# Rework of the expert (FFN) phase: down-projection output buffering in PSUM, order of sorted-row loads and stores, early loading of expert indices, and the hand-over back to the attention heads

A Trainium2 kernel in raw Bass, reviewed for correctness before it was run.

## The reference

~~~python
import numpy as np
import jax
import jax.numpy as jnp
def _softmax(x, axis=-1):
    return jax.nn.softmax(x, axis=axis)
def _gelu(x):
    return jax.nn.gelu(x, approximate=True)
def _silu(x):
    return jax.nn.silu(x)
def _sigmoid(x):
    return jax.nn.sigmoid(x)
def _layernorm(x, axis=-1, eps=1e-05):
    m = jnp.mean(x, axis=axis, keepdims=True)
    v = jnp.var(x, axis=axis, keepdims=True)
    return (x - m) / jnp.sqrt(v + eps)
def _scatter_add(tgt, idx, src, axis=0):
    return tgt.at[idx].add(src)
def _segment_sum(src, seg, n):
    return jax.ops.segment_sum(src, seg, n)
kernel_name = 'mk_recurrent_d1_jaxref_r4_ee35cf'
def setup_inputs(seed: int=0):
    np.random.seed(seed)
    _w = jnp.asarray
    def _L0_attn_setup():
        import jax, jax.numpy as jnp
        import numpy as np
        N_HEADS = 16
        ROPE_BASE = 10000.0
        def _rope(x):
            B, L, H, Dh = x.shape
            half = Dh // 2
            inv_freq = 1.0 / ROPE_BASE ** (jnp.arange(0, half, dtype=jnp.float32) / half)
            ang = jnp.arange(L, dtype=jnp.float32)[:, None] * inv_freq[None, :]
            cos = jnp.concatenate([jnp.cos(ang), jnp.cos(ang)], axis=-1).astype(x.dtype)
            sin = jnp.concatenate([jnp.sin(ang), jnp.sin(ang)], axis=-1).astype(x.dtype)
            cos = cos[None, :, None, :]
            sin = sin[None, :, None, :]
            x1, x2 = (x[..., :half], x[..., half:])
            rot = jnp.concatenate([-x2, x1], axis=-1)
            return x * cos + rot * sin
        key = jax.random.key(seed)
        k1, k2, k3 = jax.random.split(key, 3)
        B, L, D = (2, 512, 256)
        x = jax.random.normal(k1, (B, L, D), dtype=jnp.float32)
        w_qkv = jax.random.normal(k2, (3 * D, D), dtype=jnp.float32) * D ** (-0.5)
        w_out = jax.random.normal(k3, (D, D), dtype=jnp.float32) * D ** (-0.5)
        return {'x': x, 'w_qkv': w_qkv, 'w_out': w_out}
    _L0_attn_in = _L0_attn_setup()
    def _L0_ffn_setup():
        import jax, jax.numpy as jnp
        import numpy as np
        B, S, H, E, D = (4, 1024, 256, 8, 64)
        key = jax.random.key(seed)
        k0, k1, k2, k3, k4 = jax.random.split(key, 5)
        scale_h = 1.0 / np.sqrt(H)
        scale_d = 1.0 / np.sqrt(D)
        return {'x': jax.random.normal(k0, (B, S, H), dtype=jnp.float32), 'gate_w': jax.random.normal(k1, (E, H), dtype=jnp.float32) * scale_h, 'wg': jax.random.normal(k2, (E, H, D), dtype=jnp.float32) * scale_h, 'wu': jax.random.normal(k3, (E, H, D), dtype=jnp.float32) * scale_h, 'wd': jax.random.normal(k4, (E, D, H), dtype=jnp.float32) * scale_d}
    _L0_ffn_in = _L0_ffn_setup()
    _d = {'L0_attn_x': _L0_attn_in['x'], 'L0_attn_w_qkv': _L0_attn_in['w_qkv'], 'L0_attn_w_out': _L0_attn_in['w_out'], 'L0_ffn_gate_w': _L0_ffn_in['gate_w'], 'L0_ffn_wg': _L0_ffn_in['wg'], 'L0_ffn_wu': _L0_ffn_in['wu'], 'L0_ffn_wd': _L0_ffn_in['wd']}
    _x0 = _d['L0_attn_x']
    _d['L0_attn_x'] = jax.random.normal(jax.random.fold_in(jax.random.key(seed), 1), (2, 2048, 256), dtype=_x0.dtype)
    del _x0
    return _d
def reference(L0_attn_x, L0_attn_w_qkv, L0_attn_w_out, L0_ffn_gate_w, L0_ffn_wg, L0_ffn_wu, L0_ffn_wd):
    def _L0_attn_ref(x, w_qkv, w_out):
        import jax, jax.numpy as jnp
        import numpy as np
        N_HEADS = 16
        ROPE_BASE = 10000.0
        def _rope(x):
            B, L, H, Dh = x.shape
            half = Dh // 2
            inv_freq = 1.0 / ROPE_BASE ** (jnp.arange(0, half, dtype=jnp.float32) / half)
            ang = jnp.arange(L, dtype=jnp.float32)[:, None] * inv_freq[None, :]
            cos = jnp.concatenate([jnp.cos(ang), jnp.cos(ang)], axis=-1).astype(x.dtype)
            sin = jnp.concatenate([jnp.sin(ang), jnp.sin(ang)], axis=-1).astype(x.dtype)
            cos = cos[None, :, None, :]
            sin = sin[None, :, None, :]
            x1, x2 = (x[..., :half], x[..., half:])
            rot = jnp.concatenate([-x2, x1], axis=-1)
            return x * cos + rot * sin
        B, L, D = x.shape
        H = N_HEADS
        Dh = D // H
        qkv = jnp.einsum('bld,ed->ble', x, w_qkv)
        q, k, v = jnp.split(qkv, 3, axis=-1)
        q = q.reshape(B, L, H, Dh)
        k = k.reshape(B, L, H, Dh)
        v = v.reshape(B, L, H, Dh)
        q = _rope(q)
        k = _rope(k)
        scale = 1.0 / jnp.sqrt(jnp.asarray(Dh, dtype=x.dtype))
        scores = jnp.einsum('blhd,bmhd->bhlm', q, k) * scale
        attn = jax.nn.softmax(scores, axis=-1)
        out = jnp.einsum('bhlm,bmhd->blhd', attn, v).reshape(B, L, D)
        return jnp.einsum('bld,ed->ble', out, w_out)
    def _L0_ffn_ref(x, gate_w, wg, wu, wd):
        import jax, jax.numpy as jnp
        import numpy as np
        B, S, H, E, D = (4, 1024, 256, 8, 64)
        b, s, h = x.shape
        xf = x.reshape(-1, h)
        logits = jnp.einsum('th,eh->te', xf, gate_w)
        expert_idx = jnp.argmax(logits, axis=-1)
        onehot = jax.nn.one_hot(expert_idx, gate_w.shape[0], dtype=x.dtype)
        g = jnp.einsum('th,ehd->etd', xf, wg)
        u = jnp.einsum('th,ehd->etd', xf, wu)
        inter = jnp.square(jax.nn.relu(g)) * u
        inter = inter * onehot.T[:, :, None]
        out = jnp.einsum('etd,edh->th', inter, wd)
        return out.reshape(b, s, h)
    x = L0_attn_x
    xn = _layernorm(x, axis=-1)
    s = _L0_attn_ref(xn, L0_attn_w_qkv, L0_attn_w_out)
    g = _silu(_L0_ffn_ref(xn, L0_ffn_gate_w, L0_ffn_wg, L0_ffn_wu, L0_ffn_wd))
    x = x + s * g
    return x
_drawn_inputs = setup_inputs
def setup_inputs(seed=0):
    import zlib
    import numpy as np
    out = dict(_drawn_inputs(seed))
    spreads = {}
    factors = {}
    for name, (base, spread) in spreads.items():
        noise = np.random.default_rng([zlib.crc32(name.encode()), seed]).standard_normal(out[name].shape)
        drawn = base * np.exp(spread * noise) if base else spread * noise
        out[name] = jnp.asarray(drawn.astype(out[name].dtype))
    for name, factor in factors.items():
        out[name] = (out[name] * factor).astype(out[name].dtype)
    return out
~~~

## The kernel before

This version passed the check below.

Parts that the change does not touch are left out, as marked.

~~~python
import concourse.bass as bass
from concourse import mybir
from contextlib import ExitStack
def layer_kernel(nc, x_in, w_in, wout_in, wg_in, wu_in, wd_in, rope_in, ident_in, rank_in, out):
    F32, BF16, F32R = mybir.dt.float32, mybir.dt.bfloat16, mybir.dt.float32r
    ALU, ACT, AX = mybir.AluOpType, mybir.ActivationFunctionType, mybir.AxisListType
    B, L, D = 2, 2048, 256
    H, DH = 16, 16
    E, DE = 8, 64
    P = 128
    NT = B * L // P
    GT = 4
    NG = NT // GT
    W = GT * P
    KC = D // P
    KB = L // P
    XCUT = (0, GT, 2 * GT, 4 * GT, NT)
    LAG = 2
    HB = KB // 2
    UNITS = {t: ((t - HB - 6, 0),) for t in range(HB + 6, 2 * HB + 6)}
    late = [(q, 1) for q in range(HB)] + [(q, u) for q in range(HB, KB) for u in range(2)]
    UNITS.update({NT + LAG - 12 + i: tuple(late[2 * i:2 * i + 2]) for i in range(12)})
    NU = 2 * KB
    NF = NT + E - 1
    ZR = 3
    FG = 3
    TBS, EB, YB = (0, 5), 1, 6
    XB = 4
    XR = 3
    SC = 11
    FB = 3
    FP = 8
    NE = -(-NF // FP) * FP
    NF2 = -(-NF // 2)
    QK = 2 * D
    VG = D + E
    NPART = 2
    KR = 3 * DH
    KS = KR + NPART
    ABASE = 64
    HM = 2 * KC
    NM = NPART * HM
    NH = B * H
    QT = L // W
    SCALE = DH ** -0.5
    EPS = 1e-5
    NC = B * KC
    NR = 4
    CP = NH // 2 // NC
    LOADS = 6
    CUTS = 4
    NBB = 3
    SPIN = 4
    WARM = 20
    PVB = 3
    AB = 4
    AHEAD = KB + 6
    GROUPS = ((0, 1), (1, 2), (2, 4))
    GROUP_OF = (0, 1, 2, 2)
    ROUND = 2 * 4
# ... lines 61 to 63 left out
    with ctx:
        def sb(name, shape, dt=F32):
            return ctx.enter_context(nc.sbuf_tensor(name, shape, dt))
        def sem(name):
            return ctx.enter_context(nc.semaphore(name))
        parts_d = nc.dram_tensor("parts_d", (NPART, 2, B * D, L), F32, kind="Internal").ap()
        onum_d = nc.dram_tensor("onum_d", (B * D, L), F32, kind="Internal").ap()
        orec_d = nc.dram_tensor("orec_d", (NH, L), F32, kind="Internal").ap()
        xs_d = nc.dram_tensor("xs_d", (NF * P, D), F32, kind="Internal").ap()
        ys_d = nc.dram_tensor("ys_d", (NF * P, D), F32, kind="Internal").ap()
# ... lines 74 to 88 left out
        ARENA = 18800
# ... lines 90 to 114 left out
        GROUPS_END = at[0]
# ... lines 116 to 118 left out
        HEADS_AT = at[0]
# ... lines 120 to 171 left out
        ps = ctx.enter_context(nc.psum_tensor("ps", [P, 8, 512], F32))
# ... lines 173 to 253 left out
        PSTORES = 16 * NPART * 2
        NW = 2
        NP = NH // 2
        BENDS = (25, 89)
# ... lines 258 to 263 left out
        BANKS = banks_of_pair()
        assert BANKS[:NBB] == [BANKS[(n - NBB) % len(BANKS)] for n in range(NBB)]
        PAIR_BUSES = [BANKS.count(i) for i in range(NBB)]
        NB2 = KB // 2
        ENDT = KB // 2
        SETUP_STEPS = 7 * (len(XCUT) - 1)
# ... lines 270 to 275 left out
        LAST_BANKS = [(4, 5, 6, 7, 0, 1, 2)[n % 7] for n in range(KB * QT)]
        def last_head(pi, s):
            return isinstance(pi, int) and pi == NP - 1 and s == 1
        def prob_of(pi, s, kb):
            return prob[kb % (2 if last_head(pi, s) else len(prob))]
        def b_bank(pi, s, kb, c):
            return LAST_BANKS[kb * QT + c] if last_head(pi, s) else BANKS[place_in_pair(s, kb, c)]
        def b_before(pi, s, kb, c):
            bank = b_bank(pi, s, kb, c)
            if last_head(pi, s):
                pairs, now = (NP - 1) * BANKS.count(bank), BANKS[:KB * QT] + LAST_BANKS[:kb * QT + c]
            else:
                pairs, now = pi * PAIR_BUSES[bank], BANKS[:place_in_pair(s, kb, c)]
            return pairs + now.count(bank)
        block = ctx.enter_context(nc.Block())
        def stack_loads(eng, head, qstack, kstack, base, done, cols=slice(0, L)):
            rows = bass.ds(head * DH, DH)
            for i, (q_part, k_part) in enumerate(((0, 0), (0, 1), (1, 0))):
                at = base + i * DH
                eng.dma_start(qstack[at:at + DH, cols], parts_d[q_part, 0, rows, cols]).then_inc(done, 16)
                eng.dma_start(kstack[at:at + DH, cols], parts_d[k_part, 1, rows, cols]).then_inc(done, 16)
        @block.sync
        def _(sp):
# ... lines 299 to 305 left out
            for p in range(NT // 2):
                b, t = divmod(p, KB // 2)
                sp.wait_ge(pt_out, 2 * p + 2)
                for m in range(NPART * 2):
                    a, qk = divmod(m, 2)
                    sp.dma_start(parts_d[a, qk, b * D:(b + 1) * D, t * 2 * P:(t + 1) * 2 * P].rearrange(
                        "(c p) t -> p c t", p=P),
                        pst[p % 2][:, m * KC:(m + 1) * KC, :]).then_inc(parts_stored[p % 2], 16)
                for i in range(2 * p, min(2 * p + 2, NF // ZR)):
                    clear_rows(i)
                if p == NT // 8 - 1:
# ... lines 317 to 321 left out
                if p == NT // 4 - 1:
                    for i in range(2):
                        sp.wait_ge(parts_stored[i], PSTORES * NT // 8)
                    stack_loads(sp, 0, qs[0], ks[0], ABASE, a_loaded[0], slice(L // 2, L))
                    stack_loads(sp, 0, qs[0], ks[0], 0, loaded[0], slice(L // 2, L))
                if p == NT // 4 + 1:
                    stack_loads(sp, 1, qs[1], ks[1], ABASE, a_loaded[1])
                if p == NT // 4 + 2:
                    stack_loads(sp, 1, qs[1], ks[1], 0, loaded[1])
            def load_a(head, s):
                stack_loads(sp, head, qs[s], ks[s], ABASE, a_loaded[s])
            def load(head, s):
                stack_loads(sp, head, qs[s], ks[s], 0, loaded[s])
            def shift(head, s):
                sp.wait_ge(mrow_ready, head + 1)
                for q in range(4):
                    sp.dma_start(qs[s][KR:KS, :].rearrange("a (t q i) -> a t q i", q=4, i=32)[:, :, q, :],
                                 mrow[32 * q:32 * (q + 1), :]).then_inc(shift_loaded[s], 16)
                    if isinstance(head, int) and head == NH - 1:
                        sp.dma_start(qs[s][ABASE + KR:ABASE + KS, :].rearrange("a (t q i) -> a t q i", q=4, i=32)[:, :, q, :],
                                     mrow[32 * q:32 * (q + 1), :]).then_inc(shift_loaded[s], 16)
            def store_sums(head, s, pi):
                sp.wait_ge(o_out[s], past(pi + 1))
# ... lines 345 to 358 left out
            def load_head(head, s):
                rows, m = slice(P - 2 * DH, P - DH), NC - 1
                sp.wait_ge(o_stored[s], past(16 * QT * NP))
                sp.dma_start(onum[rows, m, :], onum_d[head * DH:(head + 1) * DH, :]).then_inc(chunk_loaded, 16)
                sp.wait_ge(rec_stored[s], past(16 * NP))
                src = orec_d[head:head + 1, :].unsqueeze(1).to_broadcast([1, DH, L])
                sp.dma_start(orec[rows, :], src).then_inc(chunk_loaded, 16)
            def load_chunk(m, p0, p1):
                rows = slice(p0 * 2 * DH, p1 * 2 * DH)
                heads = slice((m * CP + p0) * 2, (m * CP + p1) * 2)
                if m:
                    sp.wait_ge(chunk_weighed, m)
                for s in range(2):
                    sp.wait_ge(o_stored[s], past(16 * QT * (m * CP + p1)))
                sp.dma_start(onum[rows, m, :], onum_d[m * P + rows.start:m * P + rows.stop, :]).then_inc(chunk_loaded, 16)
                for s in range(2):
                    sp.wait_ge(rec_stored[s], past(16 * (m * CP + p1)))
                src = orec_d[heads, :].unsqueeze(1).to_broadcast([(p1 - p0) * 2, DH, L])
                sp.dma_start(orec[rows, :], src).then_inc(chunk_loaded, 16)
            shift(0, 0)
            for i in range(2):
# ... lines 380 to 382 left out
            def load_sorted(g):
                if g >= XR:
                    sp.wait_ge(xs_turned, (g - XR + 1) * FG)
                sp.dma_start(xs[g % XR], xs_d[g * FG * P:(g + 1) * FG * P, :].rearrange(
                    "(z p) d -> p z d", p=P)).then_inc(xs_loaded[g % XR], 16)
            def store_sorted(g):
                sp.wait_ge(y_out, (g + 1) * FG)
                sp.dma_start(ys_d[g * FG * P:(g + 1) * FG * P, :].rearrange("(z p) d -> p z d", p=P),
                             ysb[g % XR]).then_inc(y_stored[g % XR], 16)
            def load_experts():
                sp.wait_ge(won_ready, 1)
                for k in range(KC):
                    for i, src in enumerate((wg_in, wu_in)):
                        sp.dma_start(wgu[:, k, :, i * DE:(i + 1) * DE],
                                     src[:, k, :].rearrange("p (e f) -> p e f", f=DE)).then_inc(expert_weights, 16)
                for half in range(2):
                    for i in range(2):
                        rows = wd2[half * DE:(half + 1) * DE, :, :].rearrange("p (c i) d -> p c i d", i=2)
                        sp.dma_start(rows[:, :, i, :], wd_in[i * DE:(i + 1) * DE, :, :]).then_inc(expert_weights, 16)
            def experts():
                for g in range(NF // FG):
                    if g + XR < NF // FG:
                        load_sorted(g + XR)
                    store_sorted(g)
            def pair(pi, between=None):
                for s in range(2):
                    n = pi * 2 + s
                    known = isinstance(n, int)
                    if not known or n + 1 < NH:
                        shift(n + 1, 1 - s)
                    if not known or n + 3 < NH:
                        sp.wait_ge(a_scored[-1], n * KB + KB)
                        load_a(n + 3, 1 - s)
                    if between and s:
                        between()
                    if known and n == NH - 1:
                        store_last()
                        continue
                    store_sums(n, s, pi)
                    if known and n == NH - 2:
                        for i in range(2):
                            sp.wait_ge(pv_done[i], past((NH - 1) * NB2))
                        sp.dma_start(x_sb[:, 0:KB, :], x_v[:, 0:KB, :]).then_inc(x_back, 16)
                    if not known or n + 2 < NH:
                        sp.wait_ge(scored[b_bank(pi, s, KB - 1, QT - 1)], b_before(pi, s, KB - 1, QT - 1) + 1)
# ... lines 428 to 434 left out
            sp.wait_ge(rows_sorted, 16 * NT)
            for g in range(XR):
                load_sorted(g)
            pair(FB - 1, experts)
            for m in range(NC):
# ... lines 440 to 442 left out
                if m == 0:
                    for i in range(XR):
                        sp.wait_ge(y_stored[i], 16 * len(range(i, NF // FG, XR)))
                if not peeled:
                    load_chunk(m, 0, CP)
# ... lines 448 to 454 left out
        def _(act):
# ... lines 456 to 472 left out
            act.wait_ge(table_set, 1)
            nc.scalar.activation(table_in[:, 1:2], table_in[:, 0:1], ACT.Sqrt, scale=0.0)
            root(0)
            def xt_copy(n, i):
# ... lines 477 to 499 left out
            for t in range(NT):
# ... lines 501 to 506 left out
                if t < 2:
                    normal(GT + 2 * t)
                    normal(GT + 2 * t + 1)
                elif t + 2 * GT - 2 < NT:
                    normal(t + 2 * GT - 2)
                if t == 1:
                    root(2)
                if t == 2 * GT - 1:
                    root(3)
            for t in range(NT - LAG, NT):
                high_part(t)
            nc.scalar.activation(table_in[:, 2:3], table_in[:, 0:1], ACT.Exp, scale=0.0)
            for i in range(2):
                act.wait_ge(parts_stored[i], PSTORES * NT // 4)
            def sums_out(s, pi):
                act.wait_ge(pv_done[1], past(pi * KB + (s + 1) * NB2))
                act.wait_ge(spread_in[s], past(pi * 16))
                act.wait_ge(o_stored[s], past(pi * (16 * QT)))
                nc.scalar.copy(osb[s], ps[:, PVB, :]).then_inc(o_out[s], 1)
            def turned_out(i):
                act.wait_ge(xs_turned, i + 1)
                if i >= XB:
                    act.wait_ge(hid_done, i - XB + 1)
                nc.scalar.copy(xsT[i % XB], ps[:, TBS[i % 2], 0:D].rearrange("p (k t) -> p k t", k=KC)).then_inc(xs_out, 1)
            def experts():
                nc.scalar.activation(table_in[:, 1:2], table_in[:, 0:1], ACT.Silu)
                turned_out(0)
                sums_out(1, FB - 1)
                turned_out(1)
                for j in range(NF2 + 3):
                    for i in (2 * j - 6, 2 * j - 5):
                        if 0 <= i < NF:
                            act.wait_ge(y_done, i + 1)
                            g, z = divmod(i, FG)
                            if g >= XR and z == 0:
                                act.wait_ge(y_stored[g % XR], g // XR * 16)
                            nc.scalar.activation(ysb[g % XR][:, z, :], ps[:, YB + i % 2, 0:D], ACT.Silu).then_inc(y_out, 1)
                    for i in (2 * j, 2 * j + 1):
                        if i + 2 < NF:
                            turned_out(i + 2)
                        if i < NF:
                            act.wait_ge(hid_done, i + 1)
                            if i >= 2:
                                act.wait_ge(inter_ready, i - 1)
                            nc.scalar.activation(hr[i % 2], ps[:, EB + i % 2, 0:DE], ACT.Relu).then_inc(relu_done, 1)
            def exps(pi, s, first):
                for kb in range(KB):
                    slots = 2 if last_head(pi, s) and kb >= 2 else len(prob)
                    if not (isinstance(pi, int) and pi * 2 * KB + s * KB + kb < slots):
                        act.wait_ge(pv_done[kb % 2], past(pi * KB + (s * NB2 + kb // 2 + 1 - slots // 2)))
                    for c in range(QT):
                        bank = b_bank(pi, s, kb, c)
                        act.wait_ge(scored[bank], b_before(pi, s, kb, c) + 1)
                        nc.scalar.activation(prob_of(pi, s, kb)[:, c * W:(c + 1) * W], ps[:, bank, :], ACT.Exp,
                                             scale=SCALE).then_inc(exp_done[bank], 1)
                        if isinstance(pi, int) and pi == 0 and s == 0 and kb == 0 and c == 2:
                            act.wait_ge(counts_done, 1)
                            nc.scalar.copy(counts, ps[:, PVB, 0:2 * E]).then_inc(counts_out, 1)
                        if kb == 1 and c == (2 if last_head(pi, s) else 1) and not first:
                            sums_out(1 - s, pi - 1 + s)
            exps(0, 0, True)
            exps(0, 1, False)
            for pi in range(1, FB):
                for s in range(2):
                    exps(pi, s, False)
            experts()
            exps(FB, 0, True)
# ... lines 574 to 586 left out
        def _(dve):
# ... lines 588 to 613 left out
            dve.wait_ge(counters_set, 1)
            nc.vector.memset(table_in[:, 0:1], 0.0).then_inc(table_set, 1)
            for k in range(2):
                dve.wait_ge(x_loaded[k], 16)
# ... lines 618 to 690 left out
            def cut_maxima(k, head, head_slot, slot_before=None, uses=None):
# ... lines 692 to 706 left out
                elif k == 3:
                    if uses is not None:
                        dve.wait_ge(shift_loaded[slot_before], uses)
                    nc.vector.transpose(mrow, mpart).then_inc(mrow_ready, 1)
            routed = [0]
# ... lines 712 to 715 left out
            def choose():
                full = [P, NT, E]
                dve.wait_ge(rows_zeroed, 16 * (NF // ZR))
                route(nc.vector.tensor_reduce(best_l, logits, AX.X, ALU.max))
                route(nc.vector.tensor_tensor(hit, logits, best_l.unsqueeze(2).to_broadcast(full), ALU.is_equal))
# ... lines 721 to 723 left out
            def experts_of_tiles(k):
# ... lines 725 to 736 left out
                elif k == 4:
                    nc.vector.tensor_copy(expert, packed_f).then_inc(expert_ready, 1)
            base[0], count[0] = SETUP_STEPS, 0
            for k in range(CUTS):
# ... lines 741 to 768 left out
            def experts():
                for j in range(NF2 + 1):
                    for i in (2 * j, 2 * j + 1):
                        if i >= NF:
                            continue
                        dve.wait_ge(relu_done, i + 1)
                        nc.vector.tensor_tensor(hu[i % 2], hr[i % 2], ps[:, EB + i % 2, DE:2 * DE], ALU.mult).then_inc(hu_ready, 1)
                        dve.wait_ge(hu_ready, i + 1)
                        if j >= 2:
                            dve.wait_ge(inter_turned, j - 1)
                        nc.vector.tensor_tensor(inter[j % 2][:, i % 2 * DE:(i % 2 + 1) * DE], hu[i % 2], hr[i % 2],
                                                ALU.mult).then_inc(inter_ready, 1)
                    if j >= 1:
                        dve.wait_ge(inter_turned, j)
                        if j >= 3:
                            dve.wait_ge(y_done, 2 * (j - 2))
                        nc.vector.tensor_copy(interT[(j - 1) % 2], ps[:, PVB, 0:P]).then_inc(inter_out, 1)
            for pi in range(FB):
                base[0], count[0] = pi * (2 * (CUTS - 1)) + (SETUP_STEPS + CUTS - 1), 0
# ... lines 788 to 815 left out
        def _(pool):
# ... lines 817 to 824 left out
            TT = nc.gpsimd.tensor_tensor
# ... lines 826 to 888 left out
            def place(so_far):
# ... lines 890 to 897 left out
                step(nc.gpsimd.tensor_copy(pos, pos_f))
                pool.wait_ge(rows_zeroed, 16 * (NF // ZR))
                pool.wait_ge(xn_ready, NG)
            def scatter(lo, hi):
# ... lines 902 to 906 left out
            def collect(lo, hi):
                if lo == 0:
                    for i in range(XR):
                        pool.wait_ge(y_stored[i], 16 * len(range(i, NF // FG, XR)))
                    pool.wait_ge(rows_sorted, 16 * NT)
                for t in range(lo, hi):
# ... lines 913 to 922 left out
            def stage_down():
                pool.wait_ge(expert_ready, 1)
                pool.wait_ge(expert_weights, 16 * 8)
                pool.wait_ge(v_staged[1], FB + 1)
# ... lines 927 to 974 left out
        def _(pe):
# ... lines 976 to 989 left out
            def qkv(t, k):
# ... lines 991 to 997 left out
                nc.tensor.matmul(ps[:, o, :], xt, w_sb[:, k, 0:QK], start=(k == 0), stop=(k == KC - 1))
                last = nc.tensor.matmul(ps[:, o + 1, 0:VG], xt, w_sb[:, k, QK:QK + VG],
                                        start=(k == 0), stop=(k == KC - 1))
                if k == KC - 1:
                    last.then_inc(qkv_done, 1)
            def turn_q(t):
# ... lines 1004 to 1006 left out
                for q in range(HM):
                    last = nc.tensor.transpose(ps[:, 5, q * P:(q + 1) * P], rq[t % 2][:, q * P:(q + 1) * P], ident[:])
                last.then_inc(pt_done, 1)
            def score_early(n, t, u):
                if n:
                    pe.wait_ge(e_reduced, n)
                else:
                    pe.wait_ge(half_loaded, 16 * 2 * LOADS)
                if n == HB:
                    pe.wait_ge(a_loaded[0], 16 * LOADS)
                    pe.wait_ge(loaded[0], 16 * LOADS)
                for h, base in enumerate((ABASE, 0)):
                    last = nc.tensor.matmul(ps[:, 6 + h, :], qs[0][base:base + KR, t * P:(t + 1) * P].bitcast(F32R),
                                            ks[0][base:base + KR, (2 * u + h) * W:(2 * u + h + 1) * W].bitcast(F32R),
                                            start=True, stop=True)
                last.then_inc(e_scored, 1)
            def spin(n, bank):
                for _ in range(n):
                    nc.tensor.matmul(ps[:, bank, 0:D], ident[:], x_sb[:, 0, :], start=True, stop=True)
            early = [0]
            def early_score(slot, i):
# ... lines 1028 to 1032 left out
            for t in range(NT):
# ... lines 1034 to 1043 left out
                if t == NT - 1:
                    pe.wait_ge(qkv_out, NT - 1)
                    spin(1, 0)
                early_score(t, 1)
            spin(SPIN, 0)
            for t in range(NT, NT + LAG):
                early_score(t, 0)
                turn_q(t - LAG)
                early_score(t, 1)
                spin(SPIN, 0)
            def score_a(t, head_slot, tile, c):
                u = GROUP_OF[c]
                if c == GROUPS[u][0]:
                    pe.wait_ge(a_reduced[u], past(t - KB))
                ins = nc.tensor.matmul(ps[:, AB + c, :], qs[head_slot][ABASE:ABASE + KR, tile * P:(tile + 1) * P].bitcast(F32R),
                                       ks[head_slot][ABASE:ABASE + KR, c * W:(c + 1) * W].bitcast(F32R), start=True, stop=True)
                if c == GROUPS[u][1] - 1:
                    ins.then_inc(a_scored[u], 1)
            def score(pi, s, kb, c):
                bank = b_bank(pi, s, kb, c)
                pe.wait_ge(exp_done[bank], past(b_before(pi, s, kb, c)))
                if last_head(pi, s) and kb * QT + c < QT:
                    pe.wait_ge(a_reduced[GROUP_OF[c]], past(NH * KB - KB))
                at = ABASE if last_head(pi, s) and c % 2 else 0
                nc.tensor.matmul(ps[:, bank, :], ks[s][at:at + KS, kb * P:(kb + 1) * P].bitcast(F32R),
                                 qs[s][at:at + KS, c * W:(c + 1) * W].bitcast(F32R), start=True, stop=True).then_inc(scored[bank], 1)
            def weigh_values(n, lo, hi):
# ... lines 1071 to 1078 left out
                for c in range(QT):
                    last = nc.tensor.matmul(ps[32 * c:32 * (c + 1), PVB, lo:hi], vst[s][:, kb, :],
                                            prob_of(pi, s, kb)[:, c * W + lo:c * W + hi],
                                            start=(kb == 0 and lo == 0), stop=(kb == KB - 1 and hi == W))
                if hi == W:
                    last.then_inc(pv_done[kb % 2], 1)
            def weigh_behind(p, first):
# ... lines 1086 to 1088 left out
                if place == 0:
                    weigh_values(step, 0, W)
                elif place == 3:
                    weigh_values(step + 1, 0, W // 2)
                elif place == 5:
                    weigh_values(step + 1, W // 2, W)
            pe.wait_ge(pt_out, NT)
            pe.wait_ge(qkv_out, NT)
            pe.wait_ge(a_loaded[1], 16 * LOADS)
            pe.wait_ge(e_reduced, NU)
            for t in range(KB, AHEAD):
                if t == AHEAD - 1:
                    pe.wait_ge(loaded[0], 16 * LOADS)
                    pe.wait_ge(shift_loaded[0], 64)
                    for c in range(QT - 1):
                        score(0, 0, 0, c)
                for c in range(QT):
                    score_a(t, t // KB, t % KB, c)
                    if c % 2:
                        spin(1, PVB)
                if t == KB + 1:
                    spin(SPIN, PVB)
            spin(2, PVB)
            pe.wait_ge(own_ready, 1)
            nc.tensor.matmul(ps[:, PVB, 0:E], before_b[:], own_b, start=True, stop=True)
            nc.tensor.matmul(ps[:, PVB, E:2 * E], ones_b[:], own_b, start=True, stop=True).then_inc(counts_done, 1)
            pe.wait_ge(counts_out, 1)
            score(0, 0, 0, QT - 1)
            def pair(pi, last_pair, hold=False):
                for s in range(2):
                    for kb in range(KB):
                        held_back = hold and s == 1 and kb == KB - 1
                        g = pi * (2 * KB) + (s * KB + kb)
                        ahead = kb + AHEAD - KB
                        with_a = (not last_pair or (s == 0 and ahead < KB)) and not (pi == FB and s == 0 and kb == 0)
                        with_b = not (held_back or (last_pair and s == 1 and kb == KB - 1))
                        a_slot = (s + 1 + ahead // KB) % 2
                        b_slot, b_pi = (s, pi) if kb < KB - 1 else (1 - s, pi + s)
                        if with_a and ahead % KB == 0:
                            pe.wait_ge(a_loaded[a_slot], (pi + 2) * (16 * LOADS))
                        if with_b and kb == KB - 1:
                            pe.wait_ge(loaded[b_slot], (pi + 1 + s) * (16 * LOADS))
                            pe.wait_ge(shift_loaded[b_slot], (pi + 1 + s) * 64 + 64 * last_head(b_pi, b_slot))
                        first = FB * 2 * KB if pi >= FB else 0
                        for c in range(QT):
                            if with_b:
                                score(b_pi, b_slot, (kb + 1) % KB, c)
                            if with_a:
                                score_a(g + AHEAD, a_slot, ahead % KB, c)
                            if last_head(b_pi, b_slot) or last_head(pi, s):
                                if s == 1 and kb == 0 and c == QT - 2:
                                    weigh_values(g - 1, 0, W)
                                if c == QT - 1:
                                    weigh_values(g - (s == 0), 0, W)
                            elif held_back:
                                if c == 0:
                                    weigh_values(g - 1, 0, W)
                                elif c == QT - 1:
                                    open_experts()
                                    weigh_values(g, 0, W)
                            else:
                                weigh_behind((g + 1) * QT + c, first)
            def turn_sorted(i):
                g, z = divmod(i, FG)
                if z == 0:
                    pe.wait_ge(xs_loaded[g % XR], (g // XR + 1) * 16)
                if i >= 2:
                    pe.wait_ge(xs_out, i - 1)
                for k in range(KC):
                    last = nc.tensor.transpose(ps[:, TBS[i % 2], k * P:(k + 1) * P], xs[g % XR][:, z, k * P:(k + 1) * P], ident[:])
                last.then_inc(xs_turned, 1)
            which, packed = {}, {}
            def expert_of(i):
                g, z = divmod(i, FP)
                if z == 0:
                    packed[g] = pe.value_load(expert[0:1, g:g + 1], min_val=0, max_val=E ** FP - 1)
                which[i] = pe.snap(packed[g] // E ** z % E, min_val=0, max_val=E - 1)
            def open_experts():
                for c in range(QT):
                    pe.wait_ge(exp_done[b_bank(FB - 1, 1, KB - 1, c)], past(b_before(FB - 1, 1, KB - 1, c) + 1))
                pe.wait_ge(expert_ready, 1)
                expert_of(0)
                turn_sorted(0)
            def experts():
                pe.wait_ge(a_reduced[GROUP_OF[TBS[1] - AB]], past(FB * 2 * KB + AHEAD - KB))
                turn_sorted(1)
                pe.wait_ge(expert_weights, 16 * 8)
                for j in range(NF2 + 2):
                    for i in (2 * j, 2 * j + 1):
                        if i + 2 < NF:
                            turn_sorted(i + 2)
                        if i < NF:
                            pe.wait_ge(xs_out, i + 1)
                            if i >= 2:
                                pe.wait_ge(relu_done, i - 1)
                                pe.wait_ge(hu_ready, i - 1)
                            for k in range(KC):
                                last = nc.tensor.matmul(ps[:, EB + i % 2, 0:2 * DE], xsT[i % XB][:, k, :],
                                                        wgu[:, k, bass.ds(which[i], 1), :], start=(k == 0), stop=(k == KC - 1))
                            last.then_inc(hid_done, 1)
                        if i + 1 < NF:
                            expert_of(i + 1)
                    if 1 <= j <= NF2:
                        if j == 1:
                            pe.wait_ge(o_out[1], past(FB))
                        pe.wait_ge(inter_ready, min(2 * j, NF))
                        if j >= 2:
                            pe.wait_ge(inter_out, j - 1)
                        nc.tensor.transpose(ps[:, PVB, 0:P], inter[(j - 1) % 2], ident[:]).then_inc(inter_turned, 1)
                    if j >= 2:
                        if j == 2:
                            pe.wait_ge(a_reduced[GROUP_OF[YB - AB]], past(FB * 2 * KB + AHEAD - KB))
                        else:
                            pe.wait_ge(y_out, 2 * (j - 2))
                        pe.wait_ge(inter_out, j - 1)
                        for i in (2 * j - 4, 2 * j - 3):
                            if i >= NF:
                                continue
                            if i % 2:
                                pe.wait_ge(down_staged, i // 2 + 1)
                                rows, weights = slice(DE, P), down_up[i // 2 % 2][DE:P, :]
                            else:
                                rows, weights = slice(0, DE), wd2[0:DE, bass.ds(which[i], 1), :]
                            which.pop(i)
                            nc.tensor.matmul(ps[:, YB + i % 2, 0:D], interT[j % 2][rows, :], weights,
                                             start=True, stop=True).then_inc(y_done, 1)
                pe.wait_ge(inter_out, NF2)
                spin(1, PVB)
                pe.wait_ge(loaded[0], (FB + 1) * (16 * LOADS))
                pe.wait_ge(shift_loaded[0], (FB + 1) * 64)
                pe.wait_ge(xs_out, NF)
                pe.wait_ge(hu_ready, NF)
                for c in range(QT - 1):
                    score(FB, 0, 0, c)
                for c in range(QT):
                    if c == 2:
                        pe.wait_ge(y_out, NF)
                    score_a(FB * (2 * KB) + AHEAD, 1, AHEAD - KB, c)
                spin(3, PVB)
            for pi in range(FB):
                pair(pi, False, hold=(pi == FB - 1))
            experts()
            score(FB, 0, 0, QT - 1)
            for pi in range(FB, NP - 1):
                pair(pi, False)
            pair(NP - 1, True)
            for b in range(B):
                for i in range(ENDT):
                    n = b * ENDT + i
                    if n == 0:
                        pe.wait_ge(wo_loaded, 16)
                    if i == 0:
                        pe.wait_ge(chunk_weighed, KC * (b + 1))
                    if b == B - 1 and i == 0:
                        pe.wait_ge(last_stored, 16 * QT)
                    if n == 1:
                        pe.wait_ge(o_out[1], past(NP))
                        pe.wait_ge(sum_rows_ready, 1)
                        pe.wait_ge(exp_done[AB], past(LAST_BANKS.count(AB)))
                        nc.tensor.matmul(ps[:, AB, :], sum_rows[:], osb[1], start=True, stop=True).then_inc(sums_spread, 1)
                    if n == PVB:
                        pe.wait_ge(o_out[1], past(NP))
                    if n >= 4:
                        pe.wait_ge(res_ready[n % 4], n // 4)
                    for t in range(2):
                        for k in range(KC):
                            last = nc.tensor.matmul(ps[:, i % 4, t * D:(t + 1) * D],
                                                    onum[:, b * KC + k, (2 * i + t) * P:(2 * i + t + 1) * P], wo_sb[:, k, :],
                                                    start=(k == 0), stop=(k == KC - 1))
                    last.then_inc(proj_done, 1)
def kernel(L0_attn_x, L0_attn_w_qkv, L0_attn_w_out, L0_ffn_gate_w, L0_ffn_wg, L0_ffn_wu, L0_ffn_wd):
# ... lines 1260 to 1262 left out
    from concourse.bass_utils import run_bass_kernel_spmd
    def rows(a):
        return np.ascontiguousarray(a.reshape(-1, 128, a.shape[-1]).transpose(1, 0, 2))
    x = np.ascontiguousarray(L0_attn_x)
# ... lines 1267 to 1271 left out
    arrays = {
        "x": x,
        "w": rows(np.concatenate([np.asarray(L0_attn_w_qkv), np.asarray(L0_ffn_gate_w)], axis=0).T),
        "wout": rows(np.asarray(L0_attn_w_out).T),
        "wg": rows(np.asarray(L0_ffn_wg).transpose(1, 0, 2).reshape(d, e * f)),
        "wu": rows(np.asarray(L0_ffn_wu).transpose(1, 0, 2).reshape(d, e * f)),
        "wd": rows(np.asarray(L0_ffn_wd).reshape(e * f, d)),
        "rope": np.tile(rows(table), (1, x.shape[0], 1)),
        "ident": np.eye(128, dtype=np.float32),
        "rank": np.tile(np.arange(e, 0, -1, dtype=np.float32), (128, 1)),
# ... lines 1282 to 1284 left out
    for name, a in arrays.items():
        feed[f"in_{name}"] = a
        args.append(nc.dram_tensor(f"in_{name}", a.shape, mybir.dt.from_np(a.dtype), kind="ExternalInput").ap())
    args.append(nc.dram_tensor("out", x.shape, mybir.dt.float32, kind="ExternalOutput").ap())
# ... lines 1289 to 1292 left out
~~~

## The change

The change tightens the schedule of the expert phase that runs between attention pairs 2 and 3. Each down-projection result takes one 256-column half of banks 6 and 7, alternating by trip, so the tensor engine can run one trip further ahead of the Silu evacuation. Stores of expert outputs are issued two groups later than before. The packed expert words are read into registers during the preceding head, the first scores of the next head are issued before the last down projection, and the Exp table is loaded at the end of the phase.

~~~diff
--- before.py
+++ after.py
@@ -402,8 +402,11 @@
             def experts():
                 for g in range(NF // FG):
                     if g + XR < NF // FG:
                         load_sorted(g + XR)
+                    if g >= 2:
+                        store_sorted(g - 2)
+                for g in range(NF // FG - 2, NF // FG):
                     store_sorted(g)
             def pair(pi, between=None):
                 for s in range(2):
                     n = pi * 2 + s
@@ -530,26 +533,28 @@
                 nc.scalar.copy(xsT[i % XB], ps[:, TBS[i % 2], 0:D].rearrange("p (k t) -> p k t", k=KC)).then_inc(xs_out, 1)
             def experts():
                 nc.scalar.activation(table_in[:, 1:2], table_in[:, 0:1], ACT.Silu)
                 turned_out(0)
+                turned_out(1)
                 sums_out(1, FB - 1)
-                turned_out(1)
                 for j in range(NF2 + 3):
                     for i in (2 * j - 6, 2 * j - 5):
                         if 0 <= i < NF:
                             act.wait_ge(y_done, i + 1)
                             g, z = divmod(i, FG)
                             if g >= XR and z == 0:
                                 act.wait_ge(y_stored[g % XR], g // XR * 16)
-                            nc.scalar.activation(ysb[g % XR][:, z, :], ps[:, YB + i % 2, 0:D], ACT.Silu).then_inc(y_out, 1)
+                            nc.scalar.activation(ysb[g % XR][:, z, :], ps[:, YB + i % 2, i // 2 % 2 * D:(i // 2 % 2 + 1) * D],
+                                                 ACT.Silu).then_inc(y_out, 1)
                     for i in (2 * j, 2 * j + 1):
                         if i + 2 < NF:
                             turned_out(i + 2)
                         if i < NF:
                             act.wait_ge(hid_done, i + 1)
                             if i >= 2:
                                 act.wait_ge(inter_ready, i - 1)
                             nc.scalar.activation(hr[i % 2], ps[:, EB + i % 2, 0:DE], ACT.Relu).then_inc(relu_done, 1)
+                nc.scalar.activation(table_in[:, 1:2], table_in[:, 0:1], ACT.Exp)
             def exps(pi, s, first):
                 for kb in range(KB):
                     slots = 2 if last_head(pi, s) and kb >= 2 else len(prob)
                     if not (isinstance(pi, int) and pi * 2 * KB + s * KB + kb < slots):
@@ -1129,8 +1134,14 @@
                         if with_b and kb == KB - 1:
                             pe.wait_ge(loaded[b_slot], (pi + 1 + s) * (16 * LOADS))
                             pe.wait_ge(shift_loaded[b_slot], (pi + 1 + s) * 64 + 64 * last_head(b_pi, b_slot))
                         first = FB * 2 * KB if pi >= FB else 0
+                        if hold and s == 1 and 2 <= kb <= 1 + NE // FP:
+                            if kb == 2:
+                                pe.wait_ge(expert_ready, 1)
+                            load_word(kb - 2)
+                            if kb == 2:
+                                expert_of(0)
                         for c in range(QT):
                             if with_b:
                                 score(b_pi, b_slot, (kb + 1) % KB, c)
                             if with_a:
@@ -1157,19 +1168,26 @@
                 for k in range(KC):
                     last = nc.tensor.transpose(ps[:, TBS[i % 2], k * P:(k + 1) * P], xs[g % XR][:, z, k * P:(k + 1) * P], ident[:])
                 last.then_inc(xs_turned, 1)
             which, packed = {}, {}
+            def load_word(g):
+                packed[g] = pe.value_load(expert[0:1, g:g + 1], min_val=0, max_val=E ** FP - 1)
             def expert_of(i):
                 g, z = divmod(i, FP)
-                if z == 0:
-                    packed[g] = pe.value_load(expert[0:1, g:g + 1], min_val=0, max_val=E ** FP - 1)
                 which[i] = pe.snap(packed[g] // E ** z % E, min_val=0, max_val=E - 1)
             def open_experts():
                 for c in range(QT):
                     pe.wait_ge(exp_done[b_bank(FB - 1, 1, KB - 1, c)], past(b_before(FB - 1, 1, KB - 1, c) + 1))
-                pe.wait_ge(expert_ready, 1)
-                expert_of(0)
                 turn_sorted(0)
+            def open_heads():
+                pe.wait_ge(loaded[0], (FB + 1) * (16 * LOADS))
+                pe.wait_ge(shift_loaded[0], (FB + 1) * 64)
+                pe.wait_ge(xs_out, NF)
+                pe.wait_ge(hu_ready, NF)
+                for c in range(QT - 1):
+                    score(FB, 0, 0, c)
+                    if c < 2:
+                        score_a(FB * (2 * KB) + AHEAD, 1, AHEAD - KB, c)
             def experts():
                 pe.wait_ge(a_reduced[GROUP_OF[TBS[1] - AB]], past(FB * 2 * KB + AHEAD - KB))
                 turn_sorted(1)
                 pe.wait_ge(expert_weights, 16 * 8)
@@ -1194,13 +1212,15 @@
                         pe.wait_ge(inter_ready, min(2 * j, NF))
                         if j >= 2:
                             pe.wait_ge(inter_out, j - 1)
                         nc.tensor.transpose(ps[:, PVB, 0:P], inter[(j - 1) % 2], ident[:]).then_inc(inter_turned, 1)
+                    if j == NF2 + 1:
+                        open_heads()
                     if j >= 2:
                         if j == 2:
                             pe.wait_ge(a_reduced[GROUP_OF[YB - AB]], past(FB * 2 * KB + AHEAD - KB))
-                        else:
-                            pe.wait_ge(y_out, 2 * (j - 2))
+                        elif j >= 4:
+                            pe.wait_ge(y_out, 2 * (j - 3))
                         pe.wait_ge(inter_out, j - 1)
                         for i in (2 * j - 4, 2 * j - 3):
                             if i >= NF:
                                 continue
@@ -1209,21 +1229,12 @@
                                 rows, weights = slice(DE, P), down_up[i // 2 % 2][DE:P, :]
                             else:
                                 rows, weights = slice(0, DE), wd2[0:DE, bass.ds(which[i], 1), :]
                             which.pop(i)
-                            nc.tensor.matmul(ps[:, YB + i % 2, 0:D], interT[j % 2][rows, :], weights,
+                            nc.tensor.matmul(ps[:, YB + i % 2, j % 2 * D:(j % 2 + 1) * D], interT[j % 2][rows, :], weights,
                                              start=True, stop=True).then_inc(y_done, 1)
-                pe.wait_ge(inter_out, NF2)
-                spin(1, PVB)
-                pe.wait_ge(loaded[0], (FB + 1) * (16 * LOADS))
-                pe.wait_ge(shift_loaded[0], (FB + 1) * 64)
-                pe.wait_ge(xs_out, NF)
-                pe.wait_ge(hu_ready, NF)
-                for c in range(QT - 1):
-                    score(FB, 0, 0, c)
-                for c in range(QT):
-                    if c == 2:
-                        pe.wait_ge(y_out, NF)
+                pe.wait_ge(y_out, NF)
+                for c in range(2, QT):
                     score_a(FB * (2 * KB) + AHEAD, 1, AHEAD - KB, c)
                 spin(3, PVB)
             for pi in range(FB):
                 pair(pi, False, hold=(pi == FB - 1))
~~~

## The check

The check is the build for the chip, then a run in the instruction-level simulator with its race detector on. The run must end, and the outputs must be finite and agree with the reference within bounds. The ways it can end:

A. it passes
B. a data race: two accesses to the same memory (SBUF, PSUM or DRAM) that nothing orders, a PSUM bank conflict among them
C. a semaphore race: a wait that different increments can meet, or an increment or clear that is not ordered with a wait and can change what the wait sees
D. deadlock or hang: instructions wait on each other for ever, whether the build finds the cycle, the simulator stops, or the run times out
E. NaN or inf turns up in an output or on the way
F. wrong values: finite, but they differ from the reference by more than the check allows
G. a read of memory that was never written or still holds another tile's data, or an access out of bounds
H. the build refuses the kernel: no space, an operand or instruction that the hardware rules do not allow, or a check of the builder such as low-precision accumulation
I. the chip stops the program with an error

## The review, before the run

Constants: NF=39, NF2=20, FG=XR=3 (13 groups), D=256, YB=6, TBS=(0,5), EB=1, PVB=3, AB=4.

**Down-projection banks (least trust).** At trip j, PE writes tiles 2j-4 and 2j-3 to banks 6 and 7, columns `j % 2 * D`. ACT reads tile i at `i // 2 % 2 * D`. Since i//2 = j-2, the halves agree.

The wait is now `pe.wait_ge(y_out, 2 * (j - 3))`, from j=4. It proves that tiles up to 2j-7 were read. That covers the last user of the same half, tiles 2j-8 and 2j-7, so no bytes overlap.

The other half of the same bank is not covered. Take j=6: PE waits for `y_out` ≥ 6 (tiles 0–5), then writes tile 8 into bank 6, columns 0:256. Tile 6 sits in bank 6, columns 256:512, and its Silu is the seventh `y_out` increment.

No other wait of PE closes this:
- `xs_out` up to 14 comes from `turned_out(13)`, in ACT trip 5.
- `relu_done` and `inter_ready` up to 12 need only relu(11), also in ACT trip 5.
- `inter_out` ≥ 5 comes from an older DVE copy.

ACT reads tile 6 at the start of its trip 6, after all of these. The ACT read of bank 6 and the PE write of bank 6 are therefore unordered on all 128 partitions. The same holds for bank 7 and for most later trips. They are also close in time: ACT turns to these Silus just after relu(2j-1), while PE waits for DVE to finish the same tile.

The Trainium skill, page "PSUM — Partial Sum Buffer", says two engines on one bank and quadrant collide even at disjoint columns. The old wait `2 * (j - 2)` covered every read of both banks. The open point is whether the detector works by bank or by byte.

**`has_written`.** These matmuls are single, with `start=True, stop=True`. Clearing bits over the bank leaves the data of the other half. Safe.

**SP order.** `load_sorted(g+3)` waits for `xs_turned` ≥ 3(g+1), then `store_sorted(g-2)` waits for `y_out` ≥ 3(g-1). Tile 3g+3 needs store g-2 before its Silu. That store needs only tile 3g+2 turned, several trips earlier. No cycle. All 13 stores are issued, and `y_stored` counts still match the ring of three.

**`turned_out(1)` before `sums_out`.** `turn_sorted(1)` needs `a_reduced[1]` ≥ `past(102)`, from scores that PE issued before the last `weigh_values`. PE still waits for `o_out[1]` before the transpose into bank 3. No cycle is visible; part of the DVE code is not shown.

**Expert words.** kb 2..6 loads words 0..4, which is 40/8 = 5. `expert_of` reaches at most word 38//8 = 4. The wait for `expert_ready` moves from the last block of this head to kb=2. It hangs only if DVE produces the words after a reduction that PE has not yet fed. SP already requires `rows_sorted` before this pair, so sorting is finished by then. This is a small remaining risk, as are five registers held live.

**`open_heads` at j=21.** `load(6)` and `shift(6)` are issued by SP before its expert loop. `xs_out` ≥ 39 frees banks 0 and 5, and `hu_ready` ≥ 39 frees 1 and 2. Bank 4 is guarded by `a_reduced[0]`. Banks 6 and 7 wait for `y_out` ≥ NF. None of the waits inside `open_heads` needs y(38), so no cycle. Removing the `inter_out` ≥ NF2 wait is covered by `inter_out` ≥ j-1 = 20 at j=21, before `spin(3, PVB)`.

**Exp preload.** It writes `table_in[:, 1:2]`, used only for such preloads, and reads an initialised column. Likely safe.

**Numerics.** The operations and operands are unchanged.

Chances: A 0.27, B 0.58, C 0.02, D 0.06, E 0.01, F 0.02, G 0.01, H 0.02, I 0.01.

Forecast: B.

## The result

The version failed with a data race.

~~~text
PsumBankConflict: PSUM bank conflict (core 0): PE WRITE(ps) and the earlier Activation READ(ps) both use PSUM bank 6, partitions 0-31, and nothing orders them: the earlier instruction is Activation instruction #590 and engine PE is only synchronized with Activation instructions through #589. Two engines may not access one 2048-byte PSUM bank within the same 32-partition quadrant at the same time, reads included and whether or not their bytes overlap (here partitions 0-127 on Activation and 0-127 on PE): the bank is one single-ported RAM per partition and the hardware does not arbitrate. On trn2 the NEFF runs to completion and NRT reports TRAINIUM_NC_ERROR_TYPE_PSUM_COLLISION (NRT_EXEC_COMPLETED_WITH_ERR, code 1004), a colliding read can return corrupted data and a colliding Activation or DVE write is mostly dropped; measured for every pairing of a PE write, an Activation read or write and a DVE read or write in one block, clean across quadrants and across banks. Order the two with a semaphore wait, or put them on different banks. (neuron-cc's scheduler fences such pairs, in a pass concourse does not run; Tile serializes the accesses to each PSUM bank.)
Prior Instruction I-2458 : ACT Activation wait:S[y_done]>=1 out=[dt.float32@arena_set+7936:[[18800, 128], [1, 256]]] in=[dt.float32@ps_set+3072:[[4096, 128], [1, 256]], 0, 1, 0] func=ActivationFunctionType.Silu  update:S[y_out]++1
Current Instruction I-9900 :  PE Matmult out=[dt.float32@ps_set+3328:[[4096, 128], [1, 256]]] in=[dt.float32@arena_set:R[PE_tmp_9898][[18800, 64], [1, 256]], dt.float32@arena_set+7808:[[18800, 64], [1, 128]]] start_tensor_calc=True stop_tensor_calc=True tile_size=(64, 128) tile_position=(0, 0)  update:S[y_done]++1
~~~

## The repair

A later version passed the same check. Against the failing version:

~~~diff
--- before.py
+++ after.py
@@ -19,18 +19,20 @@
     HB = KB // 2
     UNITS = {t: ((t - HB - 6, 0),) for t in range(HB + 6, 2 * HB + 6)}
     late = [(q, 1) for q in range(HB)] + [(q, u) for q in range(HB, KB) for u in range(2)]
     UNITS.update({NT + LAG - 12 + i: tuple(late[2 * i:2 * i + 2]) for i in range(12)})
     NU = 2 * KB
     NF = NT + E - 1
     ZR = 3
     FG = 3
     TBS, EB, YB = (0, 5), 1, 6
+    def y_bank(i):
+        return YB + i % 2 if i < NF - 1 else TBS[0]
     XB = 4
     XR = 3
     SC = 11
     FB = 3
     FP = 8
     NE = -(-NF // FP) * FP
     NF2 = -(-NF // 2)
     QK = 2 * D
     VG = D + E
@@ -537,20 +539,19 @@
                 turned_out(1)
                 sums_out(1, FB - 1)
                 for j in range(NF2 + 3):
                     for i in (2 * j - 6, 2 * j - 5):
                         if 0 <= i < NF:
                             act.wait_ge(y_done, i + 1)
                             g, z = divmod(i, FG)
                             if g >= XR and z == 0:
                                 act.wait_ge(y_stored[g % XR], g // XR * 16)
-                            nc.scalar.activation(ysb[g % XR][:, z, :], ps[:, YB + i % 2, i // 2 % 2 * D:(i // 2 % 2 + 1) * D],
-                                                 ACT.Silu).then_inc(y_out, 1)
+                            nc.scalar.activation(ysb[g % XR][:, z, :], ps[:, y_bank(i), 0:D], ACT.Silu).then_inc(y_out, 1)
                     for i in (2 * j, 2 * j + 1):
                         if i + 2 < NF:
                             turned_out(i + 2)
                         if i < NF:
                             act.wait_ge(hid_done, i + 1)
                             if i >= 2:
                                 act.wait_ge(inter_ready, i - 1)
                             nc.scalar.activation(hr[i % 2], ps[:, EB + i % 2, 0:DE], ACT.Relu).then_inc(relu_done, 1)
                 nc.scalar.activation(table_in[:, 1:2], table_in[:, 0:1], ACT.Exp)
@@ -1177,22 +1178,21 @@
             def open_experts():
                 for c in range(QT):
                     pe.wait_ge(exp_done[b_bank(FB - 1, 1, KB - 1, c)], past(b_before(FB - 1, 1, KB - 1, c) + 1))
                 turn_sorted(0)
             def open_heads():
                 pe.wait_ge(loaded[0], (FB + 1) * (16 * LOADS))
                 pe.wait_ge(shift_loaded[0], (FB + 1) * 64)
                 pe.wait_ge(xs_out, NF)
                 pe.wait_ge(hu_ready, NF)
-                for c in range(QT - 1):
-                    score(FB, 0, 0, c)
-                    if c < 2:
-                        score_a(FB * (2 * KB) + AHEAD, 1, AHEAD - KB, c)
+                for c in range(2):
+                    score(FB, 0, 0, c + 1)
+                    score_a(FB * (2 * KB) + AHEAD, 1, AHEAD - KB, c)
             def experts():
                 pe.wait_ge(a_reduced[GROUP_OF[TBS[1] - AB]], past(FB * 2 * KB + AHEAD - KB))
                 turn_sorted(1)
                 pe.wait_ge(expert_weights, 16 * 8)
                 for j in range(NF2 + 2):
                     for i in (2 * j, 2 * j + 1):
                         if i + 2 < NF:
                             turn_sorted(i + 2)
                         if i < NF:
@@ -1212,33 +1212,34 @@
                         pe.wait_ge(inter_ready, min(2 * j, NF))
                         if j >= 2:
                             pe.wait_ge(inter_out, j - 1)
                         nc.tensor.transpose(ps[:, PVB, 0:P], inter[(j - 1) % 2], ident[:]).then_inc(inter_turned, 1)
                     if j == NF2 + 1:
                         open_heads()
                     if j >= 2:
                         if j == 2:
                             pe.wait_ge(a_reduced[GROUP_OF[YB - AB]], past(FB * 2 * KB + AHEAD - KB))
-                        elif j >= 4:
-                            pe.wait_ge(y_out, 2 * (j - 3))
+                        elif j <= NF2:
+                            pe.wait_ge(y_out, 2 * (j - 2))
                         pe.wait_ge(inter_out, j - 1)
                         for i in (2 * j - 4, 2 * j - 3):
                             if i >= NF:
                                 continue
                             if i % 2:
                                 pe.wait_ge(down_staged, i // 2 + 1)
                                 rows, weights = slice(DE, P), down_up[i // 2 % 2][DE:P, :]
                             else:
                                 rows, weights = slice(0, DE), wd2[0:DE, bass.ds(which[i], 1), :]
                             which.pop(i)
-                            nc.tensor.matmul(ps[:, YB + i % 2, j % 2 * D:(j % 2 + 1) * D], interT[j % 2][rows, :], weights,
+                            nc.tensor.matmul(ps[:, y_bank(i), 0:D], interT[j % 2][rows, :], weights,
                                              start=True, stop=True).then_inc(y_done, 1)
                 pe.wait_ge(y_out, NF)
+                score(FB, 0, 0, 0)
                 for c in range(2, QT):
                     score_a(FB * (2 * KB) + AHEAD, 1, AHEAD - KB, c)
                 spin(3, PVB)
             for pi in range(FB):
                 pair(pi, False, hold=(pi == FB - 1))
             experts()
             score(FB, 0, 0, QT - 1)
             for pi in range(FB, NP - 1):
                 pair(pi, False)
~~~

## Which parts matter

Each of these was run through the same check:

- only the part of the repair at lines 1221 to 1222 (from `elif j >= 4:`) of the failing version: failed with a data race ("PsumBankConflict: PSUM bank conflict (core 0): Activation READ(ps) and the earlier PE WRITE(ps) both use PSUM bank 6, partitions 0-31, and nothing orders them: the earlier instruction is PE instruction #2021 and engine Activation is only synchronized with PE instructions through #2014. Two engines may not access one 2048-byte PSUM bank within the same 32-partition quadrant at the same time, reads included and whether or not their bytes overlap (here partitions 0-127 on PE and 0-127 on Activation): the bank is one single-ported RAM per partition and the h")
- the repair without its part at lines 546 to 547 (from `nc.scalar.activation(ysb[g % XR][:, z, :], ps[:, YB + i % 2, i // 2 % `) of the failing version: gave wrong values ("output 0 (2, 2048, 256): relative error 5.955e-01 (under 2e-2 is asked for); farthest at (0, 226, 26): 21.620437622070312 for -0.19706770777702332")
- the repair without its part at lines 1233 to 1236 (from `nc.tensor.matmul(ps[:, YB + i % 2, j % 2 * D:(j % 2 + 1) * D], interT[`) of the failing version: failed with a data race ("PsumBankConflict: PSUM bank conflict (core 0): Activation READ(ps) and the earlier PE WRITE(ps) both use PSUM bank 6, partitions 0-31, and nothing orders them: the earlier instruction is PE instruction #2020 and engine Activation is only synchronized with PE instructions through #2014. Two engines may not access one 2048-byte PSUM bank within the same 32-partition quadrant at the same time, reads included and whether or not their bytes overlap (here partitions 0-127 on PE and 0-127 on Activation): the bank is one single-ported RAM per partition and the h")
- only the part of the repair at lines 28 to 28 (from `XB = 4`) of the failing version: failed with a data race, as before
- only the part of the repair at lines 1186 to 1189 (from `for c in range(QT - 1):`) of the failing version: failed with a data race, as before
- the repair without its part at lines 1186 to 1189 (from `for c in range(QT - 1):`) of the failing version: failed with a data race, as before

## Why

**The fault.** The change puts two down-projection tiles into one PSUM bank. PE writes tile i to bank `YB + i % 2`, columns `j % 2 * D:(j % 2 + 1) * D`, and ACT reads it at `i // 2 % 2 * D`. The wait for ACT is loosened to fit:

`elif j >= 4: pe.wait_ge(y_out, 2 * (j - 3))`

That protects the half written two trips earlier. It does not protect the bank, because the other half may still be under an ACT read.

**The reported pair.**
- The prior instruction waits for `y_done>=1`. From `act.wait_ge(y_done, i + 1)` it is the Silu of tile 0. Its input `ps_set+3072` is 6·512, so bank 6, columns 0:256.
- The matmul writes `ps_set+3328`, so bank 6, columns 256:512. Its register-addressed weights mark an even tile, and the second half means j is odd. At j=4 PE waits for `y_out` ≥ 2 and so knows of tile 0's Silu. The write is therefore tile 2 at j=3, the one trip after the first down projections (j=2) with no `y_out` wait.
- PE's strongest ties to ACT at j=3 are `relu_done` ≥ 6 and `inter_ready` ≥ 6, which both imply the Relu of tile 5, the last ACT instruction of trip 2. The next ACT instruction is the Silu of tile 0. This fits "only synchronized with Activation instructions through #589" against #590.

**The repair.** Two pieces remove the fault.
- For j = 3 to 20 the wait is again `2 * (j - 2)`, which covers every earlier read of both banks.
- At j=21 there is no `y_out` wait, but `y_bank` sends tile 38 to bank 0. The last reader there is `turned_out(38)`, covered by `pe.wait_ge(xs_out, NF)`.

This orders the accesses, so it is a cure. Most of the intended run-ahead is given up.

**What the runs of parts show.**
- Wait alone: the race moves. PE #2021 lies 7 after #2014. Tile 36, tile 37, five matmuls of `open_heads` and tile 38 give that distance. So it is ACT's read of tile 36 against tile 38's write at j=21, where this form does not wait.
- Without the matmul part: #2020, one matmul fewer in the repaired `open_heads`. Tile 38 still goes to bank 6.
- Without the ACT part: wrong values, because ACT reads halves that PE no longer writes. That edit is needed to match the layout and adds no ordering.
- The `y_bank` definition alone, or the `open_heads` part alone, leaves the race.
- Without the `open_heads` part: a race whose text is not printed. By the code, `open_heads` would still issue score 0 before tile 38, and the repair issues it again afterwards. `banks_of_pair` is left out, but the repair's order suggests that score 0 uses bank 0, where tile 38 now goes. The exact pair is not settled.

The store order, `load_word`, the swap of `turned_out(1)` and `sums_out`, and the Exp preload all stay in the passing version and have no part in the fault.

**A smaller candidate cure (not run):** keep the halves and wait `2 * (j - 2)` for every j ≥ 3, j=21 included. The first partial run supports this up to j=20.

## On a chip

Yes, whenever the two accesses overlap in time. The Trainium skill, page "PSUM — Partial Sum Buffer", reports measured collisions between a TensorE write and a ScalarE read of one bank and quadrant, disjoint columns included: the run ends with status 1004 and the reader mostly gets wrong data. No chip run of this kernel is shown, so how often the overlap would occur is not known.

## The review in hindsight

The forecast was right. The step that decided it was "The other half of the same bank is not covered", followed by checking that `xs_out`, `relu_done`, `inter_ready` and `inter_out` all reach back only to the previous ACT trip.

Two weaknesses remain. The example was j=6 with tiles 8 and 6, although the review had itself noted that the wait starts "from j=4". At j=3 there is no `y_out` wait at all, and by the tool's message that is where the check stopped, on tile 2 against the Silu of tile 0. Working j=3, the trip that the new branch leaves without a wait, would have given the exact pair.

The review also left 0.27 on a pass and named as its doubt "The open point is whether the detector works by bank or by byte". The check's own item B counts a PSUM bank conflict among the data races, and the page the review cites reports that conflict on the chip at disjoint columns too, which was reason to give a pass less.

## What to carry to other kernels

Splitting one PSUM bank into two buffers does not let one engine write a half while another reads the other half: ordering is needed per bank and 32-partition quadrant. When a change loosens a wait to match a deeper buffer, check that the extra slots are separate banks. Then work out the wait for a middle trip and for the first few and last trips of the loop, where a branch may drop it entirely. If the last item is moved to a different bank, check who else uses that bank at that moment, and move writer and reader together.
